# A change to a kernel

A Trainium2 kernel in Tile for eight cores. Each change is traced through the code before it is run; then its result is given, and at the end why.

## The inputs

From the reference program:

~~~python
kernel_name = 'mk_adaln_d1_jaxref_r8_e18a4b'
~~~

The reference program's inputs, by name, type and shape, before any split over the cores:

~~~text
L0_attn_x: bfloat16 [2, 1024, 256]
L0_attn_Wq: bfloat16 [256, 256]
L0_attn_Wk: bfloat16 [256, 256]
L0_attn_Wv: bfloat16 [256, 256]
L0_attn_Wg1: bfloat16 [256, 16]
L0_attn_Wg2: bfloat16 [16, 256]
L0_attn_bg2: bfloat16 [256]
L0_attn_Wgate: bfloat16 [256, 256]
L0_attn_norm_w: bfloat16 [16]
L0_attn_Wo: bfloat16 [256, 256]
L0_ffn_gate_w: bfloat16 [8, 256]
L0_ffn_expert_fc1: bfloat16 [8, 176, 256]
L0_ffn_expert_fc2: bfloat16 [8, 176, 256]
L0_ffn_expert_proj: bfloat16 [8, 256, 176]
L0_ffn_shared_fc1: bfloat16 [704, 256]
L0_ffn_shared_fc2: bfloat16 [704, 256]
L0_ffn_shared_proj: bfloat16 [256, 704]
L0_ffn_shared_gate_w: bfloat16 [1, 256]
L0_c: bfloat16 [2, 256]
L0_wmod: bfloat16 [256, 1536]
~~~

## The kernel

This version passes the check below. Parts that the changes do not touch are left out, as marked.

~~~python
import numpy as np
from concourse import bass, mybir
AF = mybir.ActivationFunctionType
ALU = mybir.AluOpType
AX = mybir.AxisListType
BF = mybir.dt.bfloat16
F32 = mybir.dt.float32
GROUPS = [list(range(8))]
EPS = 1e-5
C_ID = 0
C_U = 128
C_X0 = 256
C_X1 = 264
C_SU = 272
C_S0 = 400
C_S1 = 528
C_BK = 656
C_RP = 784
C_CM = 912
C_ON = 976
C_ME = 977
C_N = 979
SEL_N = 17 * 128
def _tables():
    p = np.arange(128)
    c = np.zeros((128, C_N), np.float32)
    c[:, C_ID:C_ID + 128] = np.eye(128)
    sc = -1.0 / 16.0
    for j in range(128):
        c[:, C_U + j] = sc * ((p // 64 == j // 64) & (p % 64 > 0) & (p <= j))
        c[:, C_SU + j] = sc * (p > j)
        c[:, C_S0 + j] = sc * (p // 64 > j // 64)
        c[:, C_S1 + j] = sc * (p // 64 >= j // 64)
        c[:, C_BK + j] = (p // 16 == j // 16) / 16.0
        c[:, C_RP + j] = p == j % 16
    c[:, C_ON] = sc
    for t, base in ((0, C_X0), (1, C_X1)):
        g = p // 64 * 128 + t * 64 + p % 64
        for k in range(4):
            hi = 64 * (k + 1)
            c[:, base + k] = sc * ((g > 64 * k) & ((g <= hi) if k < 3 else (g < 256)))
            c[:, base + 4 + k] = sc * (g <= 64 * k)
    for l in range(64):
        c[:, C_CM + l] = (p % 64) <= l
    c[:, C_ME] = 0.25 * ((p // 16) % 2 == 0)
    c[:, C_ME + 1] = 0.25 * ((p // 16) % 2 == 1)
    sel = np.zeros((9, 17, 128), np.float32)
    for r in range(8):
        sel[r, r, :] = 1
        sel[r, 8 + r, 0:48] = 1
        sel[8, 8 + r, 48:128] = 1
    sel[8, 16, :] = 1
    return c, sel.reshape(9, SEL_N)
def input_shard_spec():
    e = ("core_a", "core_b", "hbm")
    return {
        "L0_attn_x": ("core_a", ("core_b", "hbm"), None),
        "L0_c": ("core_a", None),
        "L0_ffn_expert_fc1": (e, None, None),
        "L0_ffn_expert_fc2": (e, None, None),
        "L0_ffn_expert_proj": (e, None, None),
    }
def kernel(tc, ins, outs):
# ... lines 64 to 69 left out
    V, S, T, G = nc.vector, nc.scalar, nc.tensor, nc.gpsimd
    ET = mybir.EngineType
    with tc.sbuf_pool(name="sb", bufs=1) as sb, tc.psum_pool(name="ps", bufs=6) as pp, \
            tc.psum_pool(name="pso", bufs=1) as po, tc.sbuf_pool(name="wk", bufs=4) as wk, \
            tc.manual_schedule(engines={ET.PE, ET.Activation, ET.DVE, ET.Pool, ET.SP}):
        def ps(shape, name, dt=F32):
            return pp.tile(shape, dt, name=name, tag="ps")
        def sbt(shape, name, dt=BF):
            return sb.tile(shape, dt, name=name)
        mine = [sbt([128, 768], f"mine{i}") for i in range(2)]
        W = [sbt([128, 8, 768], f"W{i}") for i in range(2)]
        st = sbt([128, 66], "st", F32)
        ST = sbt([128, 8, 66], "ST", F32)
        yt = [sbt([128, 256], "y0"), sbt([128, 128], "y1a"), sbt([128, 128], "y1b")]
        YT = [sbt([128, 8, 256], f"Y{t}") for t in range(2)]
        with tc.collective(replica_groups=GROUPS, shared_outs=[W[0][:], W[1][:], ST[:], YT[0][:], YT[1][:]], sems=6) as cc:
            S.preload_act_table_set("natural_log_exp_and_others")
            D = nc.sync
            xd = ins["L0_attn_x"][0]
            x = sbt([128, 2, 256], "x")
            D.dma_start(out=x[0:64], in_=xd[0:128].rearrange("(t l) c -> l t c", t=2))
            D.dma_start(out=x[64:128], in_=xd[128:256].rearrange("(t l) c -> l t c", t=2))
            cT = sbt([128, 2], "cT")
            D.dma_start(out=cT[:], in_=ins["L0_c"][0].rearrange("(p k) -> p k", k=2))
            wg1 = sbt([128, 2, 16], "wg1")
            D.dma_start(out=wg1[:], in_=ins["L0_attn_Wg1"].rearrange("(k p) n -> p k n", p=128))
            ct = sbt([128, C_N], "ct")
            D.dma_start(out=ct[:, 0:272], in_=ctab_d[:, 0:272])
            wm = sbt([128, 2, 1536], "wm")
            wmd = ins["L0_wmod"].rearrange("(p k) n -> p k n", k=2)
            D.dma_start(out=wm[:, :, 0:512], in_=wmd[:, :, 0:512])
            wg2 = sbt([16, 256], "wg2")
            D.dma_start(out=wg2[:], in_=ins["L0_attn_Wg2"][:, :])
            bg2 = sbt([1, 256], "bg2")
            D.dma_start(out=bg2[:], in_=ins["L0_attn_bg2"][:].unsqueeze(0))
            def wload(key, name):
                t = sbt([128, 2, 256], name)
                D.dma_start(out=t[:], in_=ins[key].rearrange("(k p) n -> p k n", p=128))
                return t
# ... lines 109 to 127 left out
            D.dma_start(out=nw[:], in_=ins["L0_attn_norm_w"][:].unsqueeze(1))
            wo = wload("L0_attn_Wo", "wo")
            xr = sbt([128, 2, 256], "xr")
            D.dma_start(out=xr[:], in_=xd.rearrange("(t p) c -> p t c", p=128))
            sel_s = sbt([9, SEL_N], "sel_s")
            D.dma_start(out=sel_s[:], in_=sel_d[:, :])
            pid = G.partition_id()
# ... lines 135 to 159 left out
            quart = V.snap(vpid % 4)
            PD = po.tile([128, 512], F32, name="PD", tag="O0")
            def dummy(n, N=512, to=None):
                to = PD if to is None else to
                for _ in range(n):
                    T.matmul(to[:, 0:N], dm[:, 0:128], dm[:, 0:N], start=True, stop=True)
            dummy(9)
            bs = sbt([128, 2, 6], "bs", F32)
            mv = sbt([128, 2, 2], "mv", F32)
            ce = sbt([128, 2], "ce", F32)
# ... lines 170 to 189 left out
            G.tensor_copy(out=idf[:], in_=idn)
            def modcol(b0, name):
                m = ps([128, 4], "pm")
                for j in range(4):
                    for k in range(2):
                        T.matmul(m[:, j:j + 1], wm[:, k, b0 + 128 * j:b0 + 128 * j + 128], sT[:, k:k + 1], start=(k == 0), stop=(k == 1))
                o = sbt([128, 4], name, F32)
                V.tensor_copy(out=o[:, 0:2], in_=m[:, 0:2])
                V.tensor_scalar(out=o[:, 2:4], in0=m[:, 2:4], scalar1=1.0, scalar2=None, op0=ALU.add)
                return o
            wgp = ps([16, 2, 128], "wgp", BF)
            for k in range(2):
                T.transpose(wgp[:, k, :], wg1[:, k, :], idn)
            wg1T = sbt([16, 2, 128], "wg1T")
            S.copy(out=wg1T[:], in_=wgp[:])
            m1 = modcol(0, "m1")
            wgf = ps([128, 2, 256], "wgf")
            for k in range(2):
                T.matmul(wgf[:, k, :], wg1T[:, k, :], wg2[:], start=True, stop=True)
            Wg = sbt([128, 2, 256], "Wg")
            xT = ps([128, 2, 256], "xT", BF)
            for t in range(2):
                for k in range(2):
                    T.transpose(xT[:, k, t * 128:t * 128 + 128], xn[:, t, k * 128:k * 128 + 128], idn)
            nz = [ps([128, 256], f"nz{t}") for t in range(2)]
            for t in range(2):
                T.matmul(nz[t][:], nrow[:], bg2[:], start=True, stop=False)
            dummy(1)
            hT = sbt([128, 2, 256], "hT")
            V.tensor_scalar(out=hT[:, 0, :], in0=xT[:, 0, :], scalar1=m1[:, 2:3], scalar2=m1[:, 0:1], op0=ALU.mult, op1=ALU.add)
            S.activation(hT[:, 1, :], xT[:, 1, :], AF.Identity, scale=m1[:, 3:4], bias=m1[:, 1:2])
            V.tensor_scalar(out=Wg[:], in0=wgf[:], scalar1=-1.0, scalar2=None, op0=ALU.mult)
            for t in range(2):
                for k in range(2):
                    T.matmul(nz[t][:], hT[:, k, t * 128:t * 128 + 128], Wg[:, k, :], start=False, stop=(k == 1))
# ... lines 225 to 242 left out
            for t in range(2):
                for k in range(2):
                    T.matmul(vp[:, t, :], hT[:, k, t * 128:t * 128 + 128], wv[:, k, :], start=(k == 0), stop=(k == 1))
            gab = ps([128, 2, 256], "gab")
            for i, b0 in enumerate((512, 1280)):
                for k in range(2):
                    T.matmul(gab[:, i, :], sTb[:, k, :], wm[:, k, b0:b0 + 256], start=(k == 0), stop=(k == 1))
            V.tensor_copy(out=mine[0][:], in_=tA[:])
            for t in range(2):
                V.tensor_tensor(out=sp[:, t, :], in0=uu[:, t, :], in1=nz[t][:], op=ALU.max)
            vt = sbt([128, 2, 256], "vt")
            S.copy(out=vt[:], in_=vp[:])
            ga_s = sbt([128, 2, 256], "ga_s", F32)
            ga_a = sbt([128, 2, 256], "ga_a", F32)
            gax = sbt([128, 2, 256], "gax", F32)
            V.tensor_scalar(out=ga_s[:], in0=gab[:], scalar1=0.0, scalar2=0.5, op0=ALU.is_ge, op1=ALU.subtract)
            H = ps([128, 2, 256], "H")
            T.matmul(H[:, 0, :], ct[:, C_SU:C_SU + 128], sp[:, 0, :], start=True, stop=False)
            T.matmul(H[:, 0, :], ct[:, C_S1:C_S1 + 128], sp[:, 1, :], start=False, stop=True)
            T.matmul(H[:, 1, :], ct[:, C_SU:C_SU + 128], sp[:, 1, :], start=True, stop=False)
            T.matmul(H[:, 1, :], ct[:, C_S0:C_S0 + 128], sp[:, 0, :], start=False, stop=True)
            Mp = ps([128, 66], "Mp")
            for k in range(2):
                for t in range(2):
                    T.matmul(Mp[:, 64 + k:65 + k], sp[:, t, k * 128:k * 128 + 128], ct[:, C_ON:C_ON + 1], start=(t == 0), stop=(t == 1))
            gt = [ps([128, 264], f"gt{k}") for k in range(2)]
            for k in range(2):
                for t in range(2):
# ... lines 271 to 329 left out
            ge = sbt([128, 2, 256], "ge", F32)
            gl = sbt([128, 2, 256], "gl", F32)
            S.copy(out=gl[:], in_=gp[:])
            tB = ps([128, 768], "tB", BF)
            for i in range(2):
                for k in range(2):
                    T.transpose(tB[:, (2 * i + k) * 128:(2 * i + k) * 128 + 128], fB[:, i, k * 128:k * 128 + 128], idn)
            for k in range(2):
                T.transpose(tB[:, 512 + 128 * k:640 + 128 * k], pAB[:, k, 128:256], idn)
            KV = [ps([128, 2, 2, 32], f"KV{cp}") for cp in range(2)]
            for t in range(2):
                for k in range(2):
                    for cp in range(2):
                        if t + cp == 2:
                            continue
                        P = slice(64 * cp, 64 * cp + 64)
                        for r in range(4):
                            c0 = k * 128 + 32 * r
                            T.matmul(KV[cp][32 * r:32 * r + 32, k, t, :], Kt[P, t, c0:c0 + 32], vt[P, t, c0:c0 + 32], start=True, stop=True)
            S.activation(ga_a[:], gab[:], AF.Abs, scale=2.0)
            S.copy(out=mine[1][:], in_=tB[:])
            incB = cc.remote_dma_broadcast_einops(W[1][:], mine[1][:], remote_sem=cc.sems[2], repeat="R p f -> S p R f")
            Ts = sbt([128, 3, 2, 32], "Ts", F32)
            V.tensor_copy(out=Ts[:, 0], in_=KV[0][:, :, 0, :])
            for c in range(1, 3):
                for k in range(2):
                    V.scalar_tensor_tensor(out=Ts[:, c, k, :], in0=Ts[:, c - 1, k, :], scalar=eG[:, k, 255 + c:256 + c],
                                           in1=KV[c // 2][:, k, c % 2, :], op0=ALU.mult, op1=ALU.add)
            AT = [ps([128, 2, 2, 2, 64], f"AT{r}") for r in range(4)]
            for t in range(2):
                for cp in range(2):
                    c0 = 128 * t + 64 * cp
                    for k in range(2):
                        for r in range(4):
                            T.matmul(AT[r][64 * cp:64 * cp + 64, t, k, :, :], Kh[32 * r:32 * r + 32, k, c0:c0 + 64],
                                     Qe[32 * r:32 * r + 32, :, k, c0:c0 + 64], start=True, stop=True)
            dummy(2)
            Sr = sbt([128, 3, 2, 32], "Sr")
            G.tensor_tensor(out=Sr[:].rearrange("p c k (e v) -> p (c k e) v", v=16), in0=Ts[:].rearrange("p c k (e v) -> p (c k e) v", v=16),
                            in1=fq[:].rearrange("p c k e -> p (c k e)").unsqueeze(2).to_broadcast([128, 12, 16]), op=ALU.mult)
# ... lines 370 to 376 left out
            for r in (0, 1):
                V.tensor_tensor(out=Am[:, r], in0=AT[r][:].rearrange("p t k e l -> p (t k e) l"), in1=cmb, op=ALU.mult)
            V.tensor_tensor(out=Am[:, 2], in0=Ae[:, 0], in1=cmb, op=ALU.mult)
            Qg = sbt([128, 2, 256], "Qg")
            for k in range(2):
                G.tensor_tensor(out=Qg[:, k, :].rearrange("p (c t l) -> p c t l", t=2, c=2), in0=Qh[:, k, :].rearrange("p (t c l) -> p c t l", t=2, c=2),
                                in1=eG[:, k, 260:264].rearrange("p (c t) -> p c t", t=2).unsqueeze(3).to_broadcast([128, 2, 2, 64]), op=ALU.mult)
            S.activation(ge[:], gl[:], AF.Relu, bias=c40[:])
            S.activation(ge[:], ge[:], AF.Exp, scale=-1.0, bias=c40[:])
            S.activation(ge[:], ge[:], AF.Ln, bias=1.0)
            S.activation(ge[:], ge[:], AF.Exp, scale=-1.0)
            V.scalar_tensor_tensor(out=gax[:], in0=ga_a[:], scalar=0.5, in1=ga_s[:], op0=ALU.max, op1=ALU.mult)
            wog = sbt([128, 2, 256], "wog")
            G.tensor_tensor(out=wog[:], in0=wo[:], in1=gax[:, 0:1, :].to_broadcast([128, 2, 256]), op=ALU.mult)
            nwp = ps([128, 1], "nwp")
            T.matmul(nwp[:], ct[0:16, C_RP:C_RP + 128], nw[:], start=True, stop=True)
            gwp = ps([128, 2, 16], "gwp", BF)
# ... lines 394 to 399 left out
            V.tensor_tensor(out=gwm[:], in0=gwT[:], in1=m2[:, 2:4].unsqueeze(2).to_broadcast([128, 2, 9]), op=ALU.mult)
            nwf = sbt([128, 1], "nwf", F32)
            V.tensor_copy(out=nwf[:], in_=nwp[:])
            O = [po.tile([128, 2, 128], F32, name=f"O{t}", tag=f"O{t}") for t in range(2)]
            def av(r):
                for t in range(2):
                    for k in range(2):
                        for e in range(2):
                            for cp in range(2):
                                P = slice(64 * cp, 64 * cp + 64)
                                T.matmul(O[cp][32 * r:32 * r + 32, k, 64 * t:64 * t + 64], Vz[P, e, t, k * 128 + 32 * r:k * 128 + 32 * r + 32],
                                         Am[P, r, t * 4 + k * 2 + e, :], start=(t == 0 and k == 0 and e == 0), stop=False)
            for r in range(4):
                av(r)
            for c in range(1, 4):
                t, cp = c % 2, c // 2
                for k in range(2):
                    for r in range(4):
                        R = slice(32 * r, 32 * r + 32)
                        T.matmul(O[cp][R, k, 64 * t:64 * t + 64], Sr[R, c - 1, k, :], Qh[R, k, 128 * t + 64 * cp:128 * t + 64 * cp + 64], start=False, stop=False)
            cc.wait_inc(cc.sems[1], incS, acquire=[ST[:]])
            V.tensor_copy(out=Tq[:, 1:4, :], in_=ST[:, bass.ds(base, 3), :])
            for j in (2, 3):
                for k in range(2):
                    V.scalar_tensor_tensor(out=Tq[:, j, 32 * k:32 * k + 32], in0=Tq[:, j - 1, 32 * k:32 * k + 32], scalar=Tq[:, j, 64 + k:65 + k],
                                           in1=Tq[:, j, 32 * k:32 * k + 32], op0=ALU.mult, op1=ALU.add)
            S0b = sbt([128, 2, 32], "S0b")
            V.tensor_copy(out=S0b[:].rearrange("p k f -> p (k f)").unsqueeze(1), in_=Tq[:, bass.ds(quart, 1), 0:64])
            gc = ps([128, 2, 16], "gc")
            for k in range(2):
                T.matmul(gc[:, 0, 0:9], onf[:], gwm[:, k, :], start=(k == 0), stop=(k == 1))
            for k in range(2):
                T.matmul(gc[:, 1, 0:9], m2[:, k:k + 1].to_broadcast([128, 128]), gwT[:, k, :], start=(k == 0), stop=(k == 1))
            for t in range(2):
                for k in range(2):
                    for r in range(4):
                        R = slice(32 * r, 32 * r + 32)
                        T.matmul(O[t][R, k, :], S0b[R, k, :], Qg[R, k, t * 128:t * 128 + 128], start=False, stop=(k == 1))
            gs = sbt([128, 2, 256], "gs")
            V.scalar_tensor_tensor(out=gs[:], in0=gl[:], scalar=nwf[:], in1=ge[:], op0=ALU.mult, op1=ALU.mult)
            cc.wait_inc(cc.sems[0], incA, acquire=[W[0][:]])
            cc.wait_inc(cc.sems[2], incB, acquire=[W[1][:]])
            for w in range(2):
                for r0 in (0, 4):
# ... lines 444 to 455 left out
            rs2 = sbt([128, 2], "rs2", F32)
            gwc = sbt([128, 2, 9], "gwc", F32)
            krow = sbt([128, 9], "krow", F32)
            PE = ps([128, 512], "PE")
            for t in range(2):
                S.activation(sq[:, t], O[t][:], AF.Square)
            for t in range(2):
# ... lines 463 to 470 left out
            for t in range(2):
                S.activation(rr[:, t], ssl[t][:], AF.Ln, bias=eps[:])
                S.activation(rb[:, t], rr[:, t], AF.Exp, scale=-0.5)
            dummy(2, to=PE)
            V.tensor_tensor(out=gwc[:], in0=gwm[:], in1=gc[:, 0:1, 0:9].to_broadcast([128, 2, 9]), op=ALU.subtract)
            V.tensor_copy(out=krow[:], in_=gc[:, 1, 0:9])
            Atl = []
# ... lines 478 to 480 left out
                Atl.append(At)
                for k in range(2):
                    T.matmul(At[:], og[:, t, k, :], wog[:, k, :], start=(k == 0), stop=(k == 1))
            dummy(3, to=PE)
            b2 = sbt([128, 2, 6], "b2", F32)
            for t in range(2):
                V.tensor_tensor(out=x1[:, t, :], in0=Atl[t][:], in1=xr[:, t, :], op=ALU.add)
                V.bn_stats(out=b2[:, t, :], in_=x1[:, t, :])
                V.bn_aggr(out=mv2[:, t, :], in_=b2[:, t, :])
                S.activation(rs2[:, t:t + 1], mv2[:, t, 1:2], AF.Ln, bias=eps[:])
                S.activation(rs2[:, t:t + 1], rs2[:, t:t + 1], AF.Exp, scale=-0.5)
            S.preload_act_table_set("silu_and_others")
            wH = sbt([128, 256], "wH")
            wHp = sbt([64, 256], "wHp")
            tH = ps([128, 4, 64], "tH", BF)
            for i in range(2):
                for k in range(2):
                    T.transpose(tH[:, 2 * i + k, :], fH[:, i, k * 128:k * 128 + 128], idn[0:64, 0:64])
            def post3(t):
                V.tensor_scalar(out=xb[:, t, :], in0=x1[:, t, :], scalar1=mv2[:, t, 0:1], scalar2=rs2[:, t:t + 1], op0=ALU.subtract, op1=ALU.mult)
            def post4(t):
                hp = ps([128, 2, 128], "hp", BF)
                for k in range(2):
                    T.transpose(hp[:, k, :], xb[:, t, k * 128:k * 128 + 128], idn)
                for k in range(2):
                    V.tensor_scalar(out=h2[:, k, t * 128:t * 128 + 128], in0=hp[:, k, :], scalar1=m2[:, 2 + k:3 + k], scalar2=m2[:, k:k + 1], op0=ALU.mult, op1=ALU.add)
            lg = []
            def router_mm():
                l = ps([128, 2, 16], "lg")
                lg.append(l)
                for t in range(2):
                    for k in range(2):
                        T.matmul(l[:, t, 0:9], x1T[:, t, k, :], gwc[:, k, :], start=(k == 0), stop=(k == 1))
            def router_T(t):
                hf = ps([128, 2, 128], "hf")
                for k in range(2):
                    T.transpose(hf[:, k, :], x1[:, t, k * 128:k * 128 + 128], idf[:])
                if t == 0:
                    S.copy(out=x1T[:, t], in_=hf[:])
                else:
                    V.tensor_copy(out=x1T[:, t], in_=hf[:])
            combT = sbt([9, 2, 128], "combT")
            def w2(n, name, dt=F32):
                return sbt([128, 2, n], name, dt)
            l9, m8, dd, th, tsg, den, ex, sm, mk = (w2(n, nm) for n, nm in ((9, "l9"), (8, "m8"), (8, "dd"), (8, "th"), (1, "tsg"), (8, "den"), (8, "ex"), (1, "sm"), (8, "mk")))
            cb = w2(9, "cb", BF)
            def router_a():
                V.tensor_tensor(out=l9[:], in0=lg[0][:, :, 0:9], in1=rs2[:].unsqueeze(2).to_broadcast([128, 2, 9]), op=ALU.mult)
                V.tensor_tensor(out=l9[:], in0=l9[:], in1=krow[:].unsqueeze(1).to_broadcast([128, 2, 9]), op=ALU.add)
                for t in range(2):
                    V.max(out=m8[:, t, :], in_=l9[:, t, 0:8])
                V.tensor_tensor(out=dd[:], in0=l9[:, :, 0:8], in1=m8[:, :, 0:1].to_broadcast([128, 2, 8]), op=ALU.subtract)
                S.activation(th[:], dd[:], AF.Tanh, scale=0.5)
                S.activation(tsg[:], l9[:, :, 8:9], AF.Tanh, scale=0.5)
            def router_b():
                V.tensor_scalar(out=den[:], in0=th[:], scalar1=-1.0, scalar2=1.0, op0=ALU.mult, op1=ALU.add)
                V.reciprocal(out=den[:], in_=den[:])
                V.scalar_tensor_tensor(out=ex[:], in0=th[:], scalar=1.0, in1=den[:], op0=ALU.add, op1=ALU.mult)
                V.tensor_reduce(out=sm[:], in_=ex[:], op=ALU.add, axis=AX.X)
                V.reciprocal(out=sm[:], in_=sm[:])
                V.tensor_tensor(out=mk[:], in0=l9[:, :, 0:8], in1=m8[:, :, 1:2].to_broadcast([128, 2, 8]), op=ALU.is_ge)
                V.tensor_tensor(out=mk[:], in0=mk[:], in1=ex[:], op=ALU.mult)
                V.tensor_tensor(out=cb[:, :, 0:8], in0=mk[:], in1=sm[:].to_broadcast([128, 2, 8]), op=ALU.mult)
                V.tensor_scalar(out=cb[:, :, 8:9], in0=tsg[:], scalar1=0.5, scalar2=0.5, op0=ALU.mult, op1=ALU.add)
                ctp = ps([9, 2, 128], "ctp", BF)
                for t in range(2):
                    T.transpose(ctp[:, t, :], cb[:, t, :], idn)
                V.tensor_copy(out=combT[:], in_=ctp[:])
            MO = {}
            GR = [(0, 0), (0, 4), (1, 0), (1, 4)]
            def up(t, g, us):
                w, r0 = GR[g]
                hh = [ps([128, 4, 128], f"h{i}") for i in range(2)]
                for i in range(2):
                    for j in range(4):
                        for k in range(2):
                            T.matmul(hh[i][:, j, :], W[w][:, r0 + j, (2 * i + k) * 128:(2 * i + k) * 128 + 128], h2[:, k, t * 128:t * 128 + 128],
                                     start=(k == 0), stop=(k == 1))
                s = wk.tile([128, 4, 128], BF, name="s", tag="s")
                S.activation(s[:], hh[0][:], AF.Silu)
                u = sbt([128, 4, 128], f"u{t}{g}")
                V.tensor_tensor(out=u[:], in0=s[:], in1=hh[1][:], op=ALU.mult)
                us.append(u)
            def uph(t, us):
                h1 = ps([64, 2, 128], "h1h")
                for i in range(2):
                    for k in range(2):
                        T.matmul(h1[:, i, :], wH[:, (2 * i + k) * 64:(2 * i + k) * 64 + 64], h2[:, k, t * 128:t * 128 + 128], start=(k == 0), stop=(k == 1))
                s = wk.tile([64, 128], BF, name="sh", tag="sh")
                S.activation(s[:], h1[:, 0, :], AF.Silu)
                u = sbt([64, 128], f"uh{t}")
                V.tensor_tensor(out=u[:], in0=s[:], in1=h1[:, 1, :], op=ALU.mult)
                us.append(u)
            def comb(t, g, us):
                w, r0 = GR[g]
                cp_ = ps([128, 4, 128], "cbp")
                for j in range(4):
                    q = 8 * w + r0 + j
                    T.matmul(cp_[:, j, :], sel_s[:, q * 128:q * 128 + 128], combT[:, t, :], start=True, stop=True)
                cs = wk.tile([128, 4, 128], BF, name="cs", tag="cs")
                S.copy(out=cs[:], in_=cp_[:])
                V.tensor_tensor(out=us[g][:], in0=us[g][:], in1=cs[:], op=ALU.mult)
            def combh(t, us):
                cp_ = ps([64, 128], "cbh")
                T.matmul(cp_[:], sel_s[:, 16 * 128:16 * 128 + 64], combT[:, t, :], start=True, stop=True)
                V.tensor_tensor(out=us[4][:], in0=us[4][:], in1=cp_[:], op=ALU.mult)
            def down(t, g, us, first=False, last=False, cols=slice(0, 256)):
                if first and t not in MO:
                    MO[t] = po.tile([128, 256], F32, name=f"MO{t}", tag=f"O{t}")
                d = slice(512 + cols.start, 512 + cols.stop)
                if g == 4:
                    T.matmul(MO[t][:, cols], us[4][:], wHp[:, cols], start=first, stop=last)
                    return
                w, r0 = GR[g]
                for j in range(4):
                    T.matmul(MO[t][:, cols], us[g][:, j, :], W[w][:, r0 + j, d], start=(first and j == 0), stop=(last and j == 3))
            od = out.rearrange("b t c -> (b t) c").rearrange("(r t p) c -> p r t c", p=128, t=2)
            incY = [0, 0]
            def fin(i, t, cols):
                y = yt[i]
                V.tensor_tensor(out=y[:], in0=MO[t][:, cols], in1=x1[:, t, cols], op=ALU.add)
                incY[t] += 0
                iy = cc.remote_dma_broadcast_einops(YT[t][:, :, cols], y[:], remote_sem=cc.sems[3 + i], repeat="R p f -> S p R f")
                return iy
            u0, u1 = [], []
            post3(0)
            post4(0)
            up(0, 0, u0)
            post3(1)
            post4(1)
            S.copy(out=wH[:].rearrange("p (a f) -> p a f", f=64), in_=tH[:])
            tHp = ps([64, 256], "tHp", BF)
            for k in range(2):
                T.transpose(tHp[:, 128 * k:128 * k + 128], pH[:, k, :], idn)
            V.tensor_tensor(out=wHp[:], in0=tHp[:], in1=gax[0:64, 1, :], op=ALU.mult)
            router_T(0)
            router_T(1)
            up(0, 1, u0)
            router_mm()
            router_a()
            up(0, 2, u0)
            router_b()
            up(0, 3, u0)
            uph(0, u0)
            comb(0, 0, u0)
            up(1, 0, u1)
            comb(0, 1, u0)
            comb(0, 2, u0)
            up(1, 1, u1)
            comb(0, 3, u0)
            combh(0, u0)
            down(0, 0, u0, first=True)
            down(0, 1, u0)
            up(1, 2, u1)
            down(0, 2, u0)
            down(0, 3, u0)
            down(0, 4, u0, last=True)
            A = slice(0, 256)
            i0 = fin(0, 0, A)
            up(1, 3, u1)
            comb(1, 0, u1)
            comb(1, 1, u1)
            uph(1, u1)
            comb(1, 2, u1)
            comb(1, 3, u1)
            combh(1, u1)
            cc.wait_inc(cc.sems[3], i0, acquire=[YT[0][:]])
            nc.sync.dma_start(out=od[:, :, 0, :], in_=YT[0][:])
            ii = []
            for i, cols in ((1, slice(0, 128)), (2, slice(128, 256))):
                down(1, 0, u1, first=True, cols=cols)
                for g in range(1, 5):
                    down(1, g, u1, last=(g == 4), cols=cols)
                ii.append(fin(i, 1, cols))
            for i in range(2):
                cc.wait_inc(cc.sems[4 + i], ii[i], acquire=[YT[1][:]])
            nc.sync.dma_start(out=od[:, :, 1, :], in_=YT[1][:])
~~~

## The check

Each version is built for the chip and then run in the instruction-level simulator with its race detector on. The run must end, and the outputs must be finite and agree with the reference within bounds. A version can fail by a data race, a semaphore race, a deadlock, NaN or inf, wrong values, a read of memory that it has not written, or a refusal by the build. The simulator fills memory that was never written with NaN and refuses most reads of bytes that still belong to an earlier tile. Tile gives a tile its slot at its first write; tiles of one tag take their slots in the order in which the code first writes them, while other ready work may be reordered; a deadlock over slots is found when the kernel is built.

## Change 1, to the kernel above

~~~diff
--- before.py
+++ after.py
@@ -87,17 +87,16 @@
             D = nc.sync
             xd = ins["L0_attn_x"][0]
             x = sbt([128, 2, 256], "x")
-            D.dma_start(out=x[0:64], in_=xd[0:128].rearrange("(t l) c -> l t c", t=2))
-            D.dma_start(out=x[64:128], in_=xd[128:256].rearrange("(t l) c -> l t c", t=2))
+            D.dma_start(out=x[:].rearrange("(u l) t c -> u l t c", u=2), in_=xd.rearrange("(u t l) c -> u l t c", u=2, t=2))
             cT = sbt([128, 2], "cT")
             D.dma_start(out=cT[:], in_=ins["L0_c"][0].rearrange("(p k) -> p k", k=2))
+            wm = sbt([128, 2, 1536], "wm")
+            wmd = ins["L0_wmod"].rearrange("(p k) n -> p k n", k=2)
+            D.dma_start(out=wm[:, :, 0:512], in_=wmd[:, :, 0:512])
             wg1 = sbt([128, 2, 16], "wg1")
             D.dma_start(out=wg1[:], in_=ins["L0_attn_Wg1"].rearrange("(k p) n -> p k n", p=128))
             ct = sbt([128, C_N], "ct")
             D.dma_start(out=ct[:, 0:272], in_=ctab_d[:, 0:272])
-            wm = sbt([128, 2, 1536], "wm")
-            wmd = ins["L0_wmod"].rearrange("(p k) n -> p k n", k=2)
-            D.dma_start(out=wm[:, :, 0:512], in_=wmd[:, :, 0:512])
             wg2 = sbt([16, 256], "wg2")
             D.dma_start(out=wg2[:], in_=ins["L0_attn_Wg2"][:, :])
             bg2 = sbt([1, 256], "bg2")
@@ -197,20 +196,20 @@
                 V.tensor_copy(out=o[:, 0:2], in_=m[:, 0:2])
                 V.tensor_scalar(out=o[:, 2:4], in0=m[:, 2:4], scalar1=1.0, scalar2=None, op0=ALU.add)
                 return o
+            m1 = modcol(0, "m1")
             wgp = ps([16, 2, 128], "wgp", BF)
             for k in range(2):
                 T.transpose(wgp[:, k, :], wg1[:, k, :], idn)
             wg1T = sbt([16, 2, 128], "wg1T")
-            S.copy(out=wg1T[:], in_=wgp[:])
-            m1 = modcol(0, "m1")
+            S.activation(wg1T[:], wgp[:], AF.Copy, scale=-1.0)
+            xT = ps([128, 2, 256], "xT", BF)
+            for t in range(2):
+                for k in range(2):
+                    T.transpose(xT[:, k, t * 128:t * 128 + 128], xn[:, t, k * 128:k * 128 + 128], idn)
             wgf = ps([128, 2, 256], "wgf")
             for k in range(2):
                 T.matmul(wgf[:, k, :], wg1T[:, k, :], wg2[:], start=True, stop=True)
             Wg = sbt([128, 2, 256], "Wg")
-            xT = ps([128, 2, 256], "xT", BF)
-            for t in range(2):
-                for k in range(2):
-                    T.transpose(xT[:, k, t * 128:t * 128 + 128], xn[:, t, k * 128:k * 128 + 128], idn)
             nz = [ps([128, 256], f"nz{t}") for t in range(2)]
             for t in range(2):
                 T.matmul(nz[t][:], nrow[:], bg2[:], start=True, stop=False)
@@ -218,7 +217,8 @@
             hT = sbt([128, 2, 256], "hT")
             V.tensor_scalar(out=hT[:, 0, :], in0=xT[:, 0, :], scalar1=m1[:, 2:3], scalar2=m1[:, 0:1], op0=ALU.mult, op1=ALU.add)
             S.activation(hT[:, 1, :], xT[:, 1, :], AF.Identity, scale=m1[:, 3:4], bias=m1[:, 1:2])
-            V.tensor_scalar(out=Wg[:], in0=wgf[:], scalar1=-1.0, scalar2=None, op0=ALU.mult)
+            V.tensor_copy(out=Wg[:, 0, :], in_=wgf[:, 0, :])
+            S.copy(out=Wg[:, 1, :], in_=wgf[:, 1, :])
             for t in range(2):
                 for k in range(2):
                     T.matmul(nz[t][:], hT[:, k, t * 128:t * 128 + 128], Wg[:, k, :], start=False, stop=(k == 1))
@@ -243,10 +243,6 @@
             for t in range(2):
                 for k in range(2):
                     T.matmul(vp[:, t, :], hT[:, k, t * 128:t * 128 + 128], wv[:, k, :], start=(k == 0), stop=(k == 1))
-            gab = ps([128, 2, 256], "gab")
-            for i, b0 in enumerate((512, 1280)):
-                for k in range(2):
-                    T.matmul(gab[:, i, :], sTb[:, k, :], wm[:, k, b0:b0 + 256], start=(k == 0), stop=(k == 1))
             V.tensor_copy(out=mine[0][:], in_=tA[:])
             for t in range(2):
                 V.tensor_tensor(out=sp[:, t, :], in0=uu[:, t, :], in1=nz[t][:], op=ALU.max)
@@ -255,7 +251,6 @@
             ga_s = sbt([128, 2, 256], "ga_s", F32)
             ga_a = sbt([128, 2, 256], "ga_a", F32)
             gax = sbt([128, 2, 256], "gax", F32)
-            V.tensor_scalar(out=ga_s[:], in0=gab[:], scalar1=0.0, scalar2=0.5, op0=ALU.is_ge, op1=ALU.subtract)
             H = ps([128, 2, 256], "H")
             T.matmul(H[:, 0, :], ct[:, C_SU:C_SU + 128], sp[:, 0, :], start=True, stop=False)
             T.matmul(H[:, 0, :], ct[:, C_S1:C_S1 + 128], sp[:, 1, :], start=False, stop=True)
@@ -330,6 +325,8 @@
             ge = sbt([128, 2, 256], "ge", F32)
             gl = sbt([128, 2, 256], "gl", F32)
             S.copy(out=gl[:], in_=gp[:])
+            S.activation(ge[:], gl[:], AF.Relu, bias=c40[:])
+            S.activation(ge[:], ge[:], AF.Exp, scale=-1.0, bias=c40[:])
             tB = ps([128, 768], "tB", BF)
             for i in range(2):
                 for k in range(2):
@@ -346,9 +343,6 @@
                         for r in range(4):
                             c0 = k * 128 + 32 * r
                             T.matmul(KV[cp][32 * r:32 * r + 32, k, t, :], Kt[P, t, c0:c0 + 32], vt[P, t, c0:c0 + 32], start=True, stop=True)
-            S.activation(ga_a[:], gab[:], AF.Abs, scale=2.0)
-            S.copy(out=mine[1][:], in_=tB[:])
-            incB = cc.remote_dma_broadcast_einops(W[1][:], mine[1][:], remote_sem=cc.sems[2], repeat="R p f -> S p R f")
             Ts = sbt([128, 3, 2, 32], "Ts", F32)
             V.tensor_copy(out=Ts[:, 0], in_=KV[0][:, :, 0, :])
             for c in range(1, 3):
@@ -363,7 +357,10 @@
                         for r in range(4):
                             T.matmul(AT[r][64 * cp:64 * cp + 64, t, k, :, :], Kh[32 * r:32 * r + 32, k, c0:c0 + 64],
                                      Qe[32 * r:32 * r + 32, :, k, c0:c0 + 64], start=True, stop=True)
-            dummy(2)
+            gab = ps([128, 2, 256], "gab")
+            for i, b0 in enumerate((512, 1280)):
+                for k in range(2):
+                    T.matmul(gab[:, i, :], sTb[:, k, :], wm[:, k, b0:b0 + 256], start=(k == 0), stop=(k == 1))
             Sr = sbt([128, 3, 2, 32], "Sr")
             G.tensor_tensor(out=Sr[:].rearrange("p c k (e v) -> p (c k e) v", v=16), in0=Ts[:].rearrange("p c k (e v) -> p (c k e) v", v=16),
                             in1=fq[:].rearrange("p c k e -> p (c k e)").unsqueeze(2).to_broadcast([128, 12, 16]), op=ALU.mult)
@@ -377,17 +374,43 @@
             for r in (0, 1):
                 V.tensor_tensor(out=Am[:, r], in0=AT[r][:].rearrange("p t k e l -> p (t k e) l"), in1=cmb, op=ALU.mult)
             V.tensor_tensor(out=Am[:, 2], in0=Ae[:, 0], in1=cmb, op=ALU.mult)
+            S.copy(out=mine[1][:], in_=tB[:])
+            incB = cc.remote_dma_broadcast_einops(W[1][:], mine[1][:], remote_sem=cc.sems[2], repeat="R p f -> S p R f")
+            S.activation(ge[:], ge[:], AF.Ln, bias=1.0)
+            S.activation(ge[:], ge[:], AF.Exp, scale=-1.0)
+            S.activation(ga_a[:], gab[:], AF.Abs, scale=2.0)
             Qg = sbt([128, 2, 256], "Qg")
             for k in range(2):
                 G.tensor_tensor(out=Qg[:, k, :].rearrange("p (c t l) -> p c t l", t=2, c=2), in0=Qh[:, k, :].rearrange("p (t c l) -> p c t l", t=2, c=2),
                                 in1=eG[:, k, 260:264].rearrange("p (c t) -> p c t", t=2).unsqueeze(3).to_broadcast([128, 2, 2, 64]), op=ALU.mult)
-            S.activation(ge[:], gl[:], AF.Relu, bias=c40[:])
-            S.activation(ge[:], ge[:], AF.Exp, scale=-1.0, bias=c40[:])
-            S.activation(ge[:], ge[:], AF.Ln, bias=1.0)
-            S.activation(ge[:], ge[:], AF.Exp, scale=-1.0)
-            V.scalar_tensor_tensor(out=gax[:], in0=ga_a[:], scalar=0.5, in1=ga_s[:], op0=ALU.max, op1=ALU.mult)
-            wog = sbt([128, 2, 256], "wog")
-            G.tensor_tensor(out=wog[:], in0=wo[:], in1=gax[:, 0:1, :].to_broadcast([128, 2, 256]), op=ALU.mult)
+            O = [po.tile([128, 2, 128], F32, name=f"O{t}", tag=f"O{t}") for t in range(2)]
+            def av(r):
+                for t in range(2):
+                    for k in range(2):
+                        for e in range(2):
+                            for cp in range(2):
+                                P = slice(64 * cp, 64 * cp + 64)
+                                T.matmul(O[cp][32 * r:32 * r + 32, k, 64 * t:64 * t + 64], Vz[P, e, t, k * 128 + 32 * r:k * 128 + 32 * r + 32],
+                                         Am[P, r, t * 4 + k * 2 + e, :], start=(t == 0 and k == 0 and e == 0), stop=False)
+            av(0)
+            av(1)
+            av(2)
+            av(3)
+            for c in range(1, 4):
+                t, cp = c % 2, c // 2
+                for k in range(2):
+                    for r in range(4):
+                        R = slice(32 * r, 32 * r + 32)
+                        T.matmul(O[cp][R, k, 64 * t:64 * t + 64], Sr[R, c - 1, k, :], Qh[R, k, 128 * t + 64 * cp:128 * t + 64 * cp + 64], start=False, stop=False)
+            wH = sbt([128, 256], "wH")
+            wHp = sbt([64, 256], "wHp")
+            tHH = ps([128, 2, 256], "tHH", BF)
+            tH = tHH[:, 0, :].rearrange("p (a f) -> p a f", f=64)
+            for i in range(2):
+                for k in range(2):
+                    T.transpose(tH[:, 2 * i + k, :], fH[:, i, k * 128:k * 128 + 128], idn[0:64, 0:64])
+            for k in range(2):
+                T.transpose(tHH[0:64, 1, 128 * k:128 * k + 128], pH[:, k, :], idn)
             nwp = ps([128, 1], "nwp")
             T.matmul(nwp[:], ct[0:16, C_RP:C_RP + 128], nw[:], start=True, stop=True)
             gwp = ps([128, 2, 16], "gwp", BF)
@@ -400,23 +423,7 @@
             V.tensor_tensor(out=gwm[:], in0=gwT[:], in1=m2[:, 2:4].unsqueeze(2).to_broadcast([128, 2, 9]), op=ALU.mult)
             nwf = sbt([128, 1], "nwf", F32)
             V.tensor_copy(out=nwf[:], in_=nwp[:])
-            O = [po.tile([128, 2, 128], F32, name=f"O{t}", tag=f"O{t}") for t in range(2)]
-            def av(r):
-                for t in range(2):
-                    for k in range(2):
-                        for e in range(2):
-                            for cp in range(2):
-                                P = slice(64 * cp, 64 * cp + 64)
-                                T.matmul(O[cp][32 * r:32 * r + 32, k, 64 * t:64 * t + 64], Vz[P, e, t, k * 128 + 32 * r:k * 128 + 32 * r + 32],
-                                         Am[P, r, t * 4 + k * 2 + e, :], start=(t == 0 and k == 0 and e == 0), stop=False)
-            for r in range(4):
-                av(r)
-            for c in range(1, 4):
-                t, cp = c % 2, c // 2
-                for k in range(2):
-                    for r in range(4):
-                        R = slice(32 * r, 32 * r + 32)
-                        T.matmul(O[cp][R, k, 64 * t:64 * t + 64], Sr[R, c - 1, k, :], Qh[R, k, 128 * t + 64 * cp:128 * t + 64 * cp + 64], start=False, stop=False)
+            dummy(2)
             cc.wait_inc(cc.sems[1], incS, acquire=[ST[:]])
             V.tensor_copy(out=Tq[:, 1:4, :], in_=ST[:, bass.ds(base, 3), :])
             for j in (2, 3):
@@ -425,18 +432,19 @@
                                            in1=Tq[:, j, 32 * k:32 * k + 32], op0=ALU.mult, op1=ALU.add)
             S0b = sbt([128, 2, 32], "S0b")
             V.tensor_copy(out=S0b[:].rearrange("p k f -> p (k f)").unsqueeze(1), in_=Tq[:, bass.ds(quart, 1), 0:64])
-            gc = ps([128, 2, 16], "gc")
-            for k in range(2):
-                T.matmul(gc[:, 0, 0:9], onf[:], gwm[:, k, :], start=(k == 0), stop=(k == 1))
-            for k in range(2):
-                T.matmul(gc[:, 1, 0:9], m2[:, k:k + 1].to_broadcast([128, 128]), gwT[:, k, :], start=(k == 0), stop=(k == 1))
             for t in range(2):
                 for k in range(2):
                     for r in range(4):
                         R = slice(32 * r, 32 * r + 32)
                         T.matmul(O[t][R, k, :], S0b[R, k, :], Qg[R, k, t * 128:t * 128 + 128], start=False, stop=(k == 1))
+            S.copy(out=wH[:], in_=tHH[:, 0, :])
             gs = sbt([128, 2, 256], "gs")
             V.scalar_tensor_tensor(out=gs[:], in0=gl[:], scalar=nwf[:], in1=ge[:], op0=ALU.mult, op1=ALU.mult)
+            V.tensor_scalar(out=ga_s[:], in0=gab[:], scalar1=0.0, scalar2=0.5, op0=ALU.is_ge, op1=ALU.subtract)
+            V.scalar_tensor_tensor(out=gax[:], in0=ga_a[:], scalar=0.5, in1=ga_s[:], op0=ALU.max, op1=ALU.mult)
+            wog = sbt([128, 2, 256], "wog")
+            G.tensor_tensor(out=wog[:], in0=wo[:], in1=gax[:, 0:1, :].to_broadcast([128, 2, 256]), op=ALU.mult)
+            V.tensor_tensor(out=wHp[:], in0=tHH[0:64, 1, :], in1=gax[0:64, 1, :], op=ALU.mult)
             cc.wait_inc(cc.sems[0], incA, acquire=[W[0][:]])
             cc.wait_inc(cc.sems[2], incB, acquire=[W[1][:]])
             for w in range(2):
@@ -471,7 +479,11 @@
             for t in range(2):
                 S.activation(rr[:, t], ssl[t][:], AF.Ln, bias=eps[:])
                 S.activation(rb[:, t], rr[:, t], AF.Exp, scale=-0.5)
-            dummy(2, to=PE)
+            gc = ps([128, 2, 16], "gc")
+            for k in range(2):
+                T.matmul(gc[:, 0, 0:9], onf[:], gwm[:, k, :], start=(k == 0), stop=(k == 1))
+            for k in range(2):
+                T.matmul(gc[:, 1, 0:9], m2[:, k:k + 1].to_broadcast([128, 128]), gwT[:, k, :], start=(k == 0), stop=(k == 1))
             V.tensor_tensor(out=gwc[:], in0=gwm[:], in1=gc[:, 0:1, 0:9].to_broadcast([128, 2, 9]), op=ALU.subtract)
             V.tensor_copy(out=krow[:], in_=gc[:, 1, 0:9])
             Atl = []
@@ -481,21 +493,20 @@
                 Atl.append(At)
                 for k in range(2):
                     T.matmul(At[:], og[:, t, k, :], wog[:, k, :], start=(k == 0), stop=(k == 1))
-            dummy(3, to=PE)
+            dummy(6, to=PE)
             b2 = sbt([128, 2, 6], "b2", F32)
-            for t in range(2):
-                V.tensor_tensor(out=x1[:, t, :], in0=Atl[t][:], in1=xr[:, t, :], op=ALU.add)
-                V.bn_stats(out=b2[:, t, :], in_=x1[:, t, :])
+            def rstd2(t):
                 V.bn_aggr(out=mv2[:, t, :], in_=b2[:, t, :])
                 S.activation(rs2[:, t:t + 1], mv2[:, t, 1:2], AF.Ln, bias=eps[:])
                 S.activation(rs2[:, t:t + 1], rs2[:, t:t + 1], AF.Exp, scale=-0.5)
+            V.tensor_tensor(out=x1[:, 0, :], in0=Atl[0][:], in1=xr[:, 0, :], op=ALU.add)
+            V.bn_stats(out=b2[:, 0, :], in_=x1[:, 0, :])
+            V.tensor_tensor(out=x1[:, 1, :], in0=Atl[1][:], in1=xr[:, 1, :], op=ALU.add)
+            rstd2(0)
+            V.bn_stats(out=b2[:, 1, :], in_=x1[:, 1, :])
+            V.tensor_scalar(out=xb[:, 0, :], in0=x1[:, 0, :], scalar1=mv2[:, 0, 0:1], scalar2=rs2[:, 0:1], op0=ALU.subtract, op1=ALU.mult)
+            rstd2(1)
             S.preload_act_table_set("silu_and_others")
-            wH = sbt([128, 256], "wH")
-            wHp = sbt([64, 256], "wHp")
-            tH = ps([128, 4, 64], "tH", BF)
-            for i in range(2):
-                for k in range(2):
-                    T.transpose(tH[:, 2 * i + k, :], fH[:, i, k * 128:k * 128 + 128], idn[0:64, 0:64])
             def post3(t):
                 V.tensor_scalar(out=xb[:, t, :], in0=x1[:, t, :], scalar1=mv2[:, t, 0:1], scalar2=rs2[:, t:t + 1], op0=ALU.subtract, op1=ALU.mult)
             def post4(t):
@@ -542,6 +553,7 @@
                 V.tensor_tensor(out=mk[:], in0=mk[:], in1=ex[:], op=ALU.mult)
                 V.tensor_tensor(out=cb[:, :, 0:8], in0=mk[:], in1=sm[:].to_broadcast([128, 2, 8]), op=ALU.mult)
                 V.tensor_scalar(out=cb[:, :, 8:9], in0=tsg[:], scalar1=0.5, scalar2=0.5, op0=ALU.mult, op1=ALU.add)
+            def router_c():
                 ctp = ps([9, 2, 128], "ctp", BF)
                 for t in range(2):
                     T.transpose(ctp[:, t, :], cb[:, t, :], idn)
@@ -558,9 +570,12 @@
                                      start=(k == 0), stop=(k == 1))
                 s = wk.tile([128, 4, 128], BF, name="s", tag="s")
                 S.activation(s[:], hh[0][:], AF.Silu)
+                us.append((s, hh[1]))
+            def u_mul(t, g, us):
+                s, h = us[g]
                 u = sbt([128, 4, 128], f"u{t}{g}")
-                V.tensor_tensor(out=u[:], in0=s[:], in1=hh[1][:], op=ALU.mult)
-                us.append(u)
+                V.tensor_tensor(out=u[:], in0=s[:], in1=h[:], op=ALU.mult)
+                us[g] = u
             def uph(t, us):
                 h1 = ps([64, 2, 128], "h1h")
                 for i in range(2):
@@ -603,41 +618,44 @@
                 iy = cc.remote_dma_broadcast_einops(YT[t][:, :, cols], y[:], remote_sem=cc.sems[3 + i], repeat="R p f -> S p R f")
                 return iy
             u0, u1 = [], []
-            post3(0)
             post4(0)
+            post3(1)
             up(0, 0, u0)
-            post3(1)
             post4(1)
-            S.copy(out=wH[:].rearrange("p (a f) -> p a f", f=64), in_=tH[:])
-            tHp = ps([64, 256], "tHp", BF)
-            for k in range(2):
-                T.transpose(tHp[:, 128 * k:128 * k + 128], pH[:, k, :], idn)
-            V.tensor_tensor(out=wHp[:], in0=tHp[:], in1=gax[0:64, 1, :], op=ALU.mult)
+            u_mul(0, 0, u0)
             router_T(0)
             router_T(1)
             up(0, 1, u0)
+            u_mul(0, 1, u0)
+            up(0, 2, u0)
             router_mm()
+            u_mul(0, 2, u0)
             router_a()
-            up(0, 2, u0)
+            up(0, 3, u0)
+            u_mul(0, 3, u0)
+            uph(0, u0)
             router_b()
-            up(0, 3, u0)
-            uph(0, u0)
+            up(1, 0, u1)
+            u_mul(1, 0, u1)
+            router_c()
             comb(0, 0, u0)
-            up(1, 0, u1)
             comb(0, 1, u0)
+            up(1, 1, u1)
+            u_mul(1, 1, u1)
             comb(0, 2, u0)
-            up(1, 1, u1)
             comb(0, 3, u0)
             combh(0, u0)
+            up(1, 2, u1)
+            u_mul(1, 2, u1)
             down(0, 0, u0, first=True)
             down(0, 1, u0)
-            up(1, 2, u1)
             down(0, 2, u0)
             down(0, 3, u0)
             down(0, 4, u0, last=True)
             A = slice(0, 256)
             i0 = fin(0, 0, A)
             up(1, 3, u1)
+            u_mul(1, 3, u1)
             comb(1, 0, u1)
             comb(1, 1, u1)
             uph(1, u1)
@@ -652,6 +670,6 @@
                 for g in range(1, 5):
                     down(1, g, u1, last=(g == 4), cols=cols)
                 ii.append(fin(i, 1, cols))
-            for i in range(2):
-                cc.wait_inc(cc.sems[4 + i], ii[i], acquire=[YT[1][:]])
-            nc.sync.dma_start(out=od[:, :, 1, :], in_=YT[1][:])
+            for i, cols in ((0, slice(0, 128)), (1, slice(128, 256))):
+                cc.wait_inc(cc.sems[4 + i], ii[i], acquire=[YT[1][:, :, cols]])
+                nc.sync.dma_start(out=od[:, :, 1, cols], in_=YT[1][:, :, cols])
~~~

### Trace

1. The hunks in order.
- Load hunk: two `x` DMAs become one, with the SBUF side viewed as `u l t c`; `wm` columns 0:512 load earlier.
- Front hunk: `m1` precedes `wgp`; the minus sign moves into `wg1T`; `xT` precedes `wgf`; the `Wg` copy is split over V and S.
- `gab` (tag "ps") moves behind the `AT` matmuls; `ga_s`, `ga_a`, `gax` and `wog` move later.
- The `ge` chain is split and moved earlier; `mine[1]` and `incB` move behind the `Am` products; a `dummy(2)` after `AT` goes.
- `O`, `av` and the `Sr` matmuls move ahead of `nwp`; `tHH` replaces `tH` and `tHp`; a `dummy(2)` is added after `nwf`.
- `gc` moves behind `rb`; `dummy(2, to=PE)` goes and `dummy(3, to=PE)` becomes 6.
- `rstd2` interleaves the statistics; `post3(0)` becomes inline; `u_mul` and `router_c` are split out.
- The `YT[1]` store becomes two stores, each behind its own wait.

2. Does the merged `x` load address the right partitions? The SBUF side is `x[:].rearrange("(u l) t c -> u l t c", u=2)`. As written, dim 0 is 2 steps of 64 rows and dim 1 is 64 steps of one row. The Trainium skill's DMA page warns that a non-leading SBUF dim stepping whole partitions builds but mis-addresses, since the partition comes from dim 0 only. On the SBUF side the two dims together step evenly over 128 rows, but on the DRAM side (u step 128 rows, l step 1 row, 64 long) they do not. Whether the builder splits or merges this is not printed. It stays open as a possible fault of values.

3. Is the sign kept in `Wg`? `wg1T` = -wgp by `AF.Copy, scale=-1.0`, so `wgf` is already negative, and the two plain copies give the old `Wg`. Both halves 0 and 1 are written before `nz` reads `Wg[:, k, :]`. The V and S copies both read one bank, the 2 KiB of `wgf`; Tile serializes two engines on one bank of one tensor. The sign is preserved.

4. Do the front "ps" tiles fit six slots? In order: `pm`, `wgp`, `xT`, `wgf`, `nz0`, `nz1`, which is six. `pm` is freed by the `o` writes, `wgp` by `S.copy`'s replacement, and neither waits for later PE work. Nothing blocks here.

5. Does the late `gab` starve the "ps" slots? The printed order is `tB`, `KV0`, `KV1`, `AT0`, `AT1`, `AT2` (six), then `AT3` and `gab` in slots that the `KV` readers free: `V.tensor_copy(out=Ts[:, 0]` and the `Ts` products. These need only `KV` and `eG`. Then `tB`, four `AT` and `gab` are held. `tHH` needs a slot: the `Am` products on V for r=0,1 free `AT0` and `AT1`, with no need of `tHH`. The readers of `AT2` and `AT3` are in left-out lines 370 to 376. `gab` is released by `ga_a` and by `ga_s`, whose V position is after `S0b`; nothing printed ahead of it on V needs a tile of PE behind `gab`, except `gwp` and `nwp`, which have slots from `AT`. No cycle appears in tag "ps".

6. Now the "po" pool, with `bufs=1`. `PD = po.tile([128, 512], F32, name="PD", tag="O0")`; `O[0]` has `tag=f"O{t}"`, thus also "O0". One slot serves both. `PD` takes it at `dummy(9)`. Who writes `PD` last, and does that come before `O[0]`'s first write?
- Before the change: `dummy(9)`, `dummy(1)`, `dummy(2)` after `AT`, then `O`, `av`. Last `PD` write before first `O[0]` write.
- After the change: `av(0)` with t=0, k=0, e=0, cp=0 writes `O[0][0:32, 0, 0:64]`, the first write of `O[0]`. Later in PE code order stands `dummy(2)` after `V.tensor_copy(out=nwf[:], in_=nwp[:])`.

7. Does that `dummy(2)` write some other tile? `def dummy(n, N=512, to=None)` has `to = PD if to is None else to`; the call passes no `to`. `PD` is not rebound in the printed lines; the tile called `PE` is another name and is created later, as `PE = ps([128, 512], "PE")`. So two matmuls write `PD[:, 0:512]` after `av(0)` to `av(3)`, the `Sr` matmuls, the `tHH` transposes and the `nwp` matmul.

8. Follow the slot. The release of `PD` depends on all its accessors, the two late matmuls included. `O[0]`'s first write needs that release, since "O0" has one slot. Thus `av(0)` waits for `dummy(2)`.

9. Could PE run `dummy(2)` ahead of `av(0)`? Its operands `dm` and `PD` are ready early, so a free scheduler could hoist it. But the context is `tc.manual_schedule(engines={ET.PE, ET.Activation, ET.DVE, ET.Pool, ET.SP})`, which names PE, so PE's instructions are expected to stay in code order. The matmuls at `dummy(2)` are behind `av(0)` in that queue. The wait is then a cycle: `av(0)` waits on `PD`'s release, the release waits on `dummy(2)`, `dummy(2)` waits behind `av(0)`.

10. Could the bytes be shared instead, giving a race or wrong sum? Slots are handed over by release only, so `O[0]` has no address until the release. The cycle is met at slot allocation, before any data.

11. The other "O" tags: `O[1]` is alone on "O1" until `MO[1]`, and `MO[0]` comes after `O[0]`'s last reader `sq`. These close, given `first and t not in MO`.

12. The up/down order. `us.append((s, hh[1]))` leaves a tuple until `u_mul`; for t=0 g=0..3, and for t=1 g=0..3, each `u_mul` precedes its `comb`. `uph(0, u0)` appends index 4 after four entries, and `uph(1, u1)` comes after `u_mul(1, 3, u1)`. `router_c` runs before `comb(0, 0, u0)`, so `combT` is written first. `xb[:, 0]` is now written inline before `post4(0)`. All are in order.

13. `tHH`: `tH` covers half 0, and `tHH[0:64, 1, ...]` is read by `wHp` on the same 64 partitions. `wH` and `wHp` are written before `uph`. `gax` is written on the line above `wog` before `wHp`. Even-length bf16 runs keep the transposes in place.

14. The two tail stores: sems 4 and 5 are awaited separately, and each store reads only the columns `fin(1)` or `fin(2)` broadcast. Closed by `acquire=[YT[1][:, :, cols]]`.

15. Weighing: the merged `x` load is a possible fault whose outcome rests on lowering. The `PD`/`O[0]` cycle on the single "O0" slot follows from printed lines and would be found at the build. The forecast is a deadlock over that slot.

Verdict before the run: it deadlocks (chance of passing: 12 in 100).

### Result

The version deadlocked.

~~~text
concourse.bass_interp.DeadlockException: Deadlock detected!
Tile O0_490 (needed by I-492, InstMatmult from kernel.py::393) is waiting for a slot of tag 'O0' (without tag= or offset=, a tile's tag is its name) of pool 'pso' (bufs=1); all of that tag's slots are held by PD_192.
If the tiles on a line above must be live at the same time, raise bufs= for their tag or give some of them another tag.
Core 0, ins I-493, InstMatmult from kernel.py::393 deadlocked waiting for instruction I-492, InstMatmult from kernel.py::393 to start in instruction I-493
Core 0, ins I-494, InstMatmult from kernel.py::393 deadlocked waiting for instruction I-492, InstMatmult from kernel.py::393 to start in instruction I-494
Core 0, ins I-498, InstMatmult from kernel.py::393 deadlocked waiting for instruction I-497, InstMatmult from kernels/tile_own_8
~~~

## Trying a fix

Steps 6 to 9 found this fault. The message's `O0_490` is `O[0]`, whose first matmul I-492 at line 393 waits for tag 'O0' (bufs=1), held by `PD_192`. The moved `dummy(2)` needs its own "ps" tile, which keeps its place behind `nwf`.

~~~diff
--- before.py
+++ after.py
@@ -424,5 +424,6 @@
             nwf = sbt([128, 1], "nwf", F32)
             V.tensor_copy(out=nwf[:], in_=nwp[:])
-            dummy(2)
+            PW = ps([128, 512], "PW")
+            dummy(2, to=PW)
             cc.wait_inc(cc.sems[1], incS, acquire=[ST[:]])
             V.tensor_copy(out=Tq[:, 1:4, :], in_=ST[:, bass.ds(base, 3), :])
~~~

`PD` has no printed write after `av(0)`, so its slot frees. `PW` takes one bank of the six "ps" slots: `gab`, `tHH`, `nwp` and `gwp` hold at most four of them, and the `AT` readers precede. It has no reader and frees after its matmuls. The left-out lines could hold more tiles. The merged `x` load may still give wrong values, which the deadlock would have hidden; that is the main risk. Chance of passing: 75 in 100.

The patched version was refused by the build.

~~~text
ValueError: Unable to balance aps with more than 3 dims for APs x_123 and L0_attn_x with shapes [2, 128, 1, 256] and [2, 64, 2, 256]; aps [[32768, 2], [256, 128], [1, 1], [1, 256]] and [[32768, 2], [256, 64], [16384, 2], [1, 256]]
Generated at kernel.py:90
ant_traceback:   File "test.py", line 546, in test_kernel
_ret = kernel(tc, ins, outs)
File "kernel.py", line 90, in kernel
D.dma_start(out=x[:].rearrange("(u l) t c -> u l t c", u=2), in_=xd.rearrange("(u t l) c -> u l t c", u=2, t=2))
I-124:  SP DMACopy out=[sym_ap(x_123)] in=[sym_ap(L0_attn_x)] queue=qSPDynamicHW mode=Copy oob_is_err=True cce_op=AluOpType.bypass single_packet=False ant_dge_precooked=False  update:S[DMAHW0_88]+=16 layer=timed_kernel
~~~

### A second try, on top of the first

The run no longer reports the slot deadlock; another fault that it hid now shows. The build refuses I-124 at kernel.py:90, the merged `x` load, because it cannot balance access patterns of more than 3 dims. On the DRAM side u steps 128 rows of 256 elements (32768), t 64 rows (16384), l one row (256) and c one element: [32768, 2], [256, 64], [16384, 2], [1, 256]. In the order u, l, t, c no neighbours merge, so four dims remain, whatever the SBUF view is. Change 1 set this off when it joined two loads. A repair has to give each DMA a fixed u, which leaves l, t, c on both sides. The two former lines do so and write the partition halves 0:64 and 64:128. The split `YT[1]` stores have three dims each and need no repair.

~~~diff
--- before.py
+++ after.py
@@ -88,5 +88,6 @@
             xd = ins["L0_attn_x"][0]
             x = sbt([128, 2, 256], "x")
-            D.dma_start(out=x[:].rearrange("(u l) t c -> u l t c", u=2), in_=xd.rearrange("(u t l) c -> u l t c", u=2, t=2))
+            D.dma_start(out=x[0:64], in_=xd[0:128].rearrange("(t l) c -> l t c", t=2))
+            D.dma_start(out=x[64:128], in_=xd[128:256].rearrange("(t l) c -> l t c", t=2))
             cT = sbt([128, 2], "cT")
             D.dma_start(out=cT[:], in_=ins["L0_c"][0].rearrange("(p k) -> p k", k=2))
~~~

Both loads are the lines that passed before change 1: three dims on each side, and together all 128 partitions of `x`. They add one DMA to the SP queue and no tile, so no slot count moves. What remains is a race or wrong values from the other hunks, such as the column-wise acquires of `YT[1]` or the moved `gab`; the trace closed these, and left-out lines leave some doubt. Chance of passing: 85 in 100.

The patched version passed the check.

The run confirms that the two patches together pass; the patched version was not run on a chip. They cure both faults and give up the merged `x` load. "needs its own "ps" tile" is too strong, since a call ahead of `av(0)` would also end the cycle. "has to give each DMA a fixed u" is false: a fixed t also leaves three DRAM dims. The default of `dummy` is still `PD`. The other hunks were not tested alone.

## Why change 1 failed

The rule that decides the first fault is that a slot passes on only after its holder's last access; it follows from the code's order and the message. In the first kernel the last printed write of `PD`, the `dummy(2)` after `AT`, preceded `O[0]`'s first write, so the shared slot did no harm.

The second fault rests on another rule, which the build's own refusal gives: a DMA must be brought to at most three dims on each side. In the DRAM pattern of this load, dims merge only where an outer step equals the inner step times the inner count. In the merged `x` load the DRAM side fails this for u over l, for l over t, and for t over c. The two loads of the first kernel each stay within one half of the partitions, so u is no dim in them and l, t and c remain.

Both faults stop the build, and the patched lines remove their causes.

On a chip. The build stops, so no program exists and nothing reaches a chip. The build stops while the instructions are being ordered, so no program exists and nothing reaches a chip.

The trace in hindsight. Steps 6 to 9 decided the first fault. Step 9's code order on PE was inferred from `tc.manual_schedule`; the deadlock bears it out.

Step 2 saw that the DRAM side of the merged `x` load does not merge, but left the outcome to the lowering and called it a possible fault of values. It is a refusal by the build, as the first try's run showed. Counting the DRAM dims in the order of the view, against the limit of three that the refusal names, would have settled it. Whether that view would also mis-address SBUF was never reached.

Recounting the slots finds no number false. Step 11 overreaches with "`O[0]`'s last reader `sq`": `sq` is only the last reader printed, since the blocks after it are left out. Steps 4 and 5 likewise count only printed "ps" tiles, and step 5 says that the `AT2` and `AT3` readers are left out. The patched version passed, so those tiles fit with `PW` added.

To carry over. When instructions are moved under a manual schedule, list for each one-slot tag the last access of the old tile, default arguments of helpers included, and check that it neither stands behind the first write of the next tile in an engine's queue nor waits for it in another way. When two DMAs are merged into one, count the dims that remain on each side after merging neighbours in the order of the view, and keep them to three.
